# A change to a kernel

A Trainium2 kernel in raw Bass. Each change is traced through the code before it is run; then its result is given, and at the end why.

## The inputs

From the reference program:

~~~python
kernel_name = 'mk_macaron_d1_jaxref_r8_90a7e0'
_drawn_inputs = setup_inputs
def setup_inputs(seed: int=0):
    np.random.seed(seed)
    _w = jnp.asarray
    def _L0_attn_setup():
        import jax, jax.numpy as jnp
        import numpy as np
        N_HEAD = 16
        EPS = 1e-05
        ROPE_BASE = 10000.0
        key = jax.random.key(seed)
        ks = jax.random.split(key, 6)
        B, T, C = (2, 256, 128)
        s = 0.02
        return {'x': jax.random.normal(ks[0], (B, T, C), dtype=jnp.float32), 'wq': jax.random.normal(ks[1], (C, C), dtype=jnp.float32) * s, 'wk': jax.random.normal(ks[2], (C, C), dtype=jnp.float32) * s, 'wv': jax.random.normal(ks[3], (C, C), dtype=jnp.float32) * s, 'wproj': jax.random.normal(ks[4], (C, C), dtype=jnp.float32) * s, 'g_rms': jnp.ones((C // N_HEAD,), dtype=jnp.float32)}
    _L0_attn_in = _L0_attn_setup()
    def _L0_ffn_setup():
        import jax, jax.numpy as jnp
        import numpy as np
        D_MODEL, D_FF, N_EXP = (128, 512, 8)
        key = jax.random.key(seed)
        ks = jax.random.split(key, 8)
        s = lambda fan_in: 1.0 / np.sqrt(fan_in)
        x = jax.random.normal(ks[0], (4, 256, D_MODEL), dtype=jnp.float32)
        Wr = jax.random.uniform(ks[1], (N_EXP, D_MODEL), jnp.float32, -s(D_MODEL), s(D_MODEL))
        br = jax.random.uniform(ks[2], (N_EXP,), jnp.float32, -s(D_MODEL), s(D_MODEL))
        W1 = jax.random.uniform(ks[3], (N_EXP, D_FF, D_MODEL), jnp.float32, -s(D_MODEL), s(D_MODEL))
        b1 = jax.random.uniform(ks[4], (N_EXP, D_FF), jnp.float32, -s(D_MODEL), s(D_MODEL))
        W2 = jax.random.uniform(ks[5], (N_EXP, D_MODEL, D_FF), jnp.float32, -s(D_FF), s(D_FF))
        b2 = jax.random.uniform(ks[6], (N_EXP, D_MODEL), jnp.float32, -s(D_FF), s(D_FF))
        return {'x': x, 'Wr': Wr, 'br': br, 'W1': W1, 'b1': b1, 'W2': W2, 'b2': b2}
    _L0_ffn_in = _L0_ffn_setup()
    _d = {'L0_attn_x': _L0_attn_in['x'], 'L0_attn_wq': _L0_attn_in['wq'], 'L0_attn_wk': _L0_attn_in['wk'], 'L0_attn_wv': _L0_attn_in['wv'], 'L0_attn_wproj': _L0_attn_in['wproj'], 'L0_attn_g_rms': _L0_attn_in['g_rms'], 'L0_ffn_Wr': _L0_ffn_in['Wr'], 'L0_ffn_br': _L0_ffn_in['br'], 'L0_ffn_W1': _L0_ffn_in['W1'], 'L0_ffn_b1': _L0_ffn_in['b1'], 'L0_ffn_W2': _L0_ffn_in['W2'], 'L0_ffn_b2': _L0_ffn_in['b2']}
    _x0 = _d['L0_attn_x']
    _d['L0_attn_x'] = jax.random.normal(jax.random.fold_in(jax.random.key(seed), 1), (16, 256, 128), dtype=_x0.dtype)
    del _x0
    return _d
def setup_inputs(seed=0):
    import zlib
    import numpy as np
    out = dict(_drawn_inputs(seed))
    spreads = {'L0_attn_g_rms': (1.0, 0.6)}
    factors = {'L0_attn_wq': 6.196, 'L0_attn_wk': 8.0, 'L0_attn_wv': 5.443, 'L0_attn_wproj': 5.307}
    for name, (base, spread) in spreads.items():
        noise = np.random.default_rng([zlib.crc32(name.encode()), seed]).standard_normal(out[name].shape)
        drawn = base * np.exp(spread * noise) if base else spread * noise
        out[name] = jnp.asarray(drawn.astype(out[name].dtype))
    for name, factor in factors.items():
        out[name] = (out[name] * factor).astype(out[name].dtype)
    return out
~~~

## The kernel

This version passes the check below. Parts that the changes do not touch are left out, as marked.

~~~python
import concourse.bass as bass
from concourse import mybir
from contextlib import ExitStack
import numpy as np
P = 128
SEQ_TILES = 2
N_SEQ = 16
N_TILES = N_SEQ * SEQ_TILES
T = SEQ_TILES * P
N_HEAD = 16
HD = P // N_HEAD
N_EXP = 8
D_FF = 512
FC = D_FF // P
EPS = 1e-5
S_TILES = N_TILES + N_EXP - 1
N_PAIR = N_TILES // 2
CH = 4
N_CHUNK = N_TILES // CH
GH = 4
N_GRP = N_HEAD // GH
R_XS = 15
FIRST_XS = 7
R_WS = 3
R_YS = 6
LEAD = 5
SPLIT = 3 * HD
R_QK = 8
R_V = 5
MAX_LEAD = 6
QKT_LEAD = 7
FIRST = -20
GROUPS = (8, 16, N_TILES)
SINGLE, SECOND = GROUPS[0] + N_EXP - 1, GROUPS[1] + N_EXP - 1
TAIL_TILE = S_TILES - 6
RAMP_PE = {22: (-19, -18, -17), 23: (-16,), 24: (-15, -14), 25: (-13,), 26: (-12,), 27: (-11, -10), 29: (-9,), 31: (-8, -7)}
RAMP_ACT = dict(RAMP_PE)
RAMP_DVE = {21: (-20,), 24: (-19, -18, -17, -16), 25: (-15, -14, -13), 27: (-12, -11), 28: (-10,), 29: (-9,), 31: (-8,), 32: (-7,)}
RAMP_POOL = {23: (-20, -19, -18, -17, -16), 25: (-15, -14), 27: (-13, -12), 28: (-11, -10), 32: (-9, -8), 33: (-7,), 34: (-6, -5), 36: (-4,),
             37: (-3,), 38: (-2, -1)}
for RAMP_X in (RAMP_PE, RAMP_ACT, RAMP_DVE):
    RAMP_X.update({t: (t - S_TILES,) for t in range(TAIL_TILE, S_TILES)})
RAMP_END = 0
NORM_TILE = {19: 1, 22: 2, 26: 3}
INVERSE_TILE = {20: 1, 23: 2, 27: 3}
HIGH_TILE = {28: 0, 33: 1}
LOW_TILE = 30
GATHERS = {5: 2, 10: 2, 15: 0, 16: 0, 17: 0}
COPY_TILE = {SINGLE + 2: 0, SECOND + 3: 1}
NMAX_TILE = S_TILES - 4
TABLES_TILE = 12
WP_TURN, WP_ROUTER = SINGLE + 1, SINGLE + 2
EARLY_LOADS = {15: (0, 1), 16: (2,), 17: (3,), 18: (4,), 19: (5,), 20: (6,), 21: (7,), 24: (8,), 26: (9,), 28: (10,), 30: (11,),
               32: (12,), 33: (13,), 34: (14,), 35: (15,)}
N_LOT = 1 + N_CHUNK
ROW = P + 3
ROW_STEP = P + 16
CAP = N_TILES * P + P
R_X2 = 15
ROUTE_LOTS = ((0, 12), (12, 20), (20, 26), (26, 32))
LAST_LOT = len(ROUTE_LOTS) - 1
POOL_NORM_AT = {32: 0, 45: 1}
POOL_LOGITS_AT = {35: 0, 48: 1}
# ... lines 64 to 75 stand in the diff
TAIL = 65
FIRST_ROWS = 3
PAUSE = 352
LONG_PAUSE = 480
STORES_BEHIND = 8
LATE_LOADS = 3
DRAIN_FIRST = {1: (65,)}
DRAIN_SECOND = {2: (66, 67), 3: (68,)}
LAST = {"norm": 3, "inverse": 6, "logits": 4, "rank": 9}
XN_AT = {-20: 0, -16: 1, -10: 2, -8: 3, -2: 4}
GATHER_STEP = [0, 1, 2, 3, 4, 5, 6, 9, 10, 13, 14, 17, 18, 21, 22, 25]
def program(nc, x, wqkvT, wpT, g_rms, wrT, br, w1T, b1, w2T, b2,
            ident, before, ones, expert_rank, tile_start, rope_cos, rope_sin, out):
    F32, F32R, I32, BF16 = mybir.dt.float32, mybir.dt.float32r, mybir.dt.int32, mybir.dt.bfloat16
    ALU, ACT, AX = mybir.AluOpType, mybir.ActivationFunctionType, mybir.AxisListType.X
    ds = bass.ds
    rows = nc.dram_tensor("rows", [N_TILES * P, ROW_STEP], F32).ap()
    slots = nc.dram_tensor("slots", [N_EXP * CAP + P, ROW], F32).ap()
    mid = nc.dram_tensor("mid", [S_TILES * P, P], F32).ap()
    mid_first = nc.dram_tensor("mid_first", [SINGLE * P, P], F32).ap()
    mid_second = nc.dram_tensor("mid_second", [SECOND * P, P], F32).ap()
    x_tiles = x.rearrange("(j p) d -> p j d", p=P)
    row_tiles = rows.rearrange("(j p) d -> p j d", p=P)
    ctx = ExitStack()
    with ctx:
        def sb(name, shape, dt=F32):
            return ctx.enter_context(nc.sbuf_tensor(name, shape, dt))
        def pb(name, shape=(P, 512), dt=F32):
            return ctx.enter_context(nc.psum_tensor(name, list(shape), dt))
        def sem(name):
            return ctx.enter_context(nc.semaphore(name))
        XX = sb("XX", [P, N_TILES, ROW_STEP])
        X, Rstd, NegMr, Id = XX[:, :, 0:P], XX[:, :, P], XX[:, :, P + 1], XX[:, :, P + 2].bitcast(I32)
        XN = sb("XN", [P, 2 * SEQ_TILES, P])
        Sent = sb("Sent", [P, ROW])
        W2 = sb("W2", [P, N_EXP * D_FF])
        B2 = sb("B2", [P, N_EXP * P])
        B1rows = sb("B1rows", [N_EXP * FC, P])
        B1T = sb("B1T", [P, N_EXP * FC])
        Wqkv = sb("Wqkv", [P, 3 * P + N_EXP])
        WrC = Wqkv[:, 2 * P:2 * P + N_EXP]
        Wp = sb("Wp", [P, P + N_EXP])
        WpT = sb("WpT", [P, P])
        Unit = sb("Unit", [P, P])
        Wr = sb("Wr", [P, N_EXP])
        Wr32 = sb("Wr32", [P, 32])
        Br = sb("Br", [P, N_EXP])
        I = sb("I", [P, P])
        Before = sb("Before", [P, P])
        Ahead = sb("Ahead", [P, P], BF16)
        Ones = sb("Ones", [P, P], BF16)
        Ranks32 = sb("Ranks32", [P, 2, S_TILES], BF16)
        Fresh = sb("Fresh", [P, N_EXP, N_TILES], BF16)
        Rank = sb("Rank", [P, N_EXP])
        Start = sb("Start", [P, S_TILES])
        Region = sb("Region", [P, N_EXP])
        G8 = sb("G8", [P, HD])
        Cos = sb("Cos", [P, SEQ_TILES, HD])
        Sin = sb("Sin", [P, SEQ_TILES, HD])
        RopeA = sb("RopeA", [P, SEQ_TILES, 2, HD])
        RopeB = sb("RopeB", [P, SEQ_TILES, 2, HD])
        St = sb("St", [P, N_TILES, 6])
        Mean = sb("Mean", [P, N_TILES])
        Dm = sb("Dm", [P, N_TILES])
        Var = sb("Var", [P, N_TILES])
        LnVar = sb("LnVar", [P, N_TILES])
        Std = sb("Std", [P, N_TILES])
        XnT = sb("XnT", [P, 2, T])
        Lg = sb("Lg", [P, N_TILES, N_EXP])
        HotE = sb("HotE", [P, N_EXP, N_TILES])
        SeenE = sb("SeenE", [P, N_EXP, N_TILES], BF16)
        Hot, Seen = (e_major[:].rearrange("p e j -> p j e") for e_major in (HotE, SeenE))
        Mx = sb("Mx", [P, N_TILES])
        OneCol = sb("OneCol", [P, N_TILES])
        Eps = sb("Eps", [P, 1])
        Base = sb("Base", [P, N_EXP])
        Pad = sb("Pad", [P, N_EXP])
        PadI = sb("PadI", [P, N_EXP], I32)
# ... lines 154 to 160 left out
        SlotF = sb("SlotF", [P, N_TILES])
        SlotI = sb("SlotI", [P, N_TILES], I32)
# ... lines 163 to 172 left out
        Run = sb("Run", [P, len(ROUTE_LOTS), N_EXP], BF16)
        Place = sb("Place", [P, N_TILES, N_EXP])
# ... lines 175 to 233 left out
        step_done = sem("step_done")
# ... lines 235 to 253 left out
        lot_out = [sem(f"lot_out{i}") for i in range(len(ROUTE_LOTS))]
        lot_ready = sem("lot_ready")
        lg_terms = sem("lg_terms")
        lg_ready = sem("lg_ready")
# ... lines 258 to 261 left out
        totals_ready = sem("totals_ready")
# ... lines 263 to 318 left out
        LOT = [None, slice(0, 2), slice(2, CH)] + [slice(CH * c, CH * c + CH) for c in range(1, N_CHUNK)]
        LN = [slice(0, N_TILES)] + LOT[1:] + [slice(a, b) for a, b in ROUTE_LOTS]
# ... lines 321 to 332 left out
        HIGH, LOW = ((0, slice(0, 3, 2)), (1, slice(0, 2))), ((0, 1), (1, 2))
# ... lines 334 to 351 left out
        for n in range(FIRST, END):
# ... lines 353 to 365 left out
            if n in RANK_AT:
                use(6, "rank", RANK_AT[n])
        use(7, "rank", len(ROUTE_LOTS) - 1)
# ... lines 369 to 372 left out
        def emptied(*key):
            return EMPTIED[where[key][0]], where[key][1]
# ... lines 375 to 380 left out
        def qkT_copied(m):
            return emptied("qkT", m) if m < QKT_LEAD else (qkT_ready, m - QKT_LEAD + 1)
# ... lines 383 to 385 left out
        def rank_bank(i):
            return bank_of("rank", i)
# ... lines 388 to 401 left out
        def count(first, n, u):
            return len([t for t in range(first, n + 1) if t % R_YS == u])
        @block.sync
        def _(sp):
# ... lines 406 to 410 left out
            for dst, src in ((Before, before), (Br, br.partition_broadcast(P)),
                             (Rank, expert_rank), (Start, tile_start.rearrange("a t -> (a t)").partition_broadcast(P))):
# ... lines 413 to 425 left out
            def maxima_rows(b):
                sp.wait_ge(*emptied("nmaxT", b))
# ... lines 428 to 430 left out
            def late_loads():
# ... lines 432 to 435 left out
                for g in range(N_GRP):
                    for h in range(GH):
                        at = 2 * GH * HD * (g // 2) + 2 * HD * h + HD * (g % 2)
                        sp.dma_start(Wp[at:at + HD, 0:P], wpT[HD * (GH * g + h):HD * (GH * g + h + 1), :]).then_inc(wp_in, 16)
                sp.dma_start(slots[N_EXP * CAP:N_EXP * CAP + P, :], Sent[:]).then_inc(sent_out, 16)
            for s in range(S_TILES):
# ... lines 442 to 444 left out
                if s in COPY_TILE:
                    tiles, whole, more = ((SINGLE, mid_first, mid_second), (SECOND, mid_second, mid))[COPY_TILE[s]]
                    for u in range(R_YS):
                        sp.wait_ge(y_kept[u], 16 * count(0, tiles - 1, u))
# ... lines 449 to 465 left out
            def fetch_rows(t, first):
                sp.dma_start(Xs2[:, t % R_X2, :], slots[ds(first, P), :]).then_inc(x2_in[t % R_X2], 16)
            sp.wait_ge(offs_ready, 1)
            firsts = [first_row(t) for t in range(FIRST_ROWS)]
            for i in range(LAST_LOT):
                sp.wait_ge(lot_out[i], 16 * (ROUTE_LOTS[i][1] - ROUTE_LOTS[i][0]))
# ... lines 472 to 476 left out
            for e in range(N_EXP):
                first = sp.value_load(SentI[0:1, e:e + 1], min_val=0, max_val=N_EXP * CAP - P)
                sp.dma_start(slots[ds(first, P), :], Sent[:]).then_inc(sent_out, 16)
# ... lines 480 to 482 left out
            sp.wait_ge(lot_out[LAST_LOT], 16 * (ROUTE_LOTS[LAST_LOT][1] - ROUTE_LOTS[LAST_LOT][0]))
# ... lines 484 to 491 left out
        def _(pool):
# ... lines 493 to 537 left out
            def stored(tiles):
                for u in range(R_YS):
                    pool.wait_ge(y_kept[u], 16 * count(0, tiles - 1, u))
            def place(i, j):
                if j == ROUTE_LOTS[i][0]:
                    pool.wait_ge(lot_ready, i + 1)
                pool.indirect_dma_start(
                    slots, bass.IndirectOffsetOnAxis(ap=SlotI[:, j:j + 1], axis=0),
# ... lines 546 to 557 left out
            def fetch(j):
                whole, tiles = (mid_first, SINGLE) if j < GROUPS[0] else (mid_second, SECOND) if j < GROUPS[1] else (mid, S_TILES)
                pool.indirect_dma_start(
                    X[:, j, :], None, whole,
                    bass.IndirectOffsetOnAxis(ap=SlotI[:, j:j + 1], axis=0),
# ... lines 563 to 565 left out
            pool_logits = [*POOL_LOGITS_AT.values(), LAST_LOT]
# ... lines 567 to 585 left out
            def rope(b, tt):
                u = b % 2
                pool.wait_ge(*emptied(f"qkv{tt}", b))
# ... lines 589 to 602 left out
                if tt == 1:
                    j = SEQ_TILES * b
                    pool.wait_ge(std_ready, lot(j))
                    nc.gpsimd.tensor_tensor(Lg[:, j:j + SEQ_TILES, :], QkRaw[:, u, :, 2 * P:2 * P + N_EXP],
# ... lines 607 to 630 left out
            def lot_logits(i):
                r = slice(*ROUTE_LOTS[i])
                shape = [P, r.stop - r.start, N_EXP]
                pool.wait_ge(ln_rstd, N_LOT + 2 + i)
                nc.gpsimd.tensor_tensor(NegMr[:, r], Mean[:, r], Rstd[:, r], ALU.mult).then_inc(lg_terms, 1)
                pool.wait_ge(*emptied("proj", r.stop // SEQ_TILES - 1))
                nc.gpsimd.tensor_tensor(Lg[:, r], Lg[:, r], Rstd[:, r].unsqueeze(2).to_broadcast(shape), ALU.mult).then_inc(lg_terms, 1)
                pool.wait_ge(lg_terms, 2 * pool_logits.index(i) + 2)
                nc.gpsimd.tensor_scalar(NegMr[:, r], NegMr[:, r], -1.0, None, ALU.mult).then_inc(ln_shift, 1)
                nc.gpsimd.tensor_tensor(Lg[:, r], Lg[:, r], Br[:].unsqueeze(1).to_broadcast(shape), ALU.add).then_inc(lg_ready, 1)
            def step(n):
                if STATS_AT.get(n - 1, 0) >= POOL_LOTS:
                    lot_layernorm(STATS_AT[n - 1])
                if n in POOL_LOGITS_AT:
                    lot_logits(POOL_LOGITS_AT[n])
# ... lines 646 to 655 left out
                for k, j in enumerate(STORE_AT.get(n, ())):
                    pool.wait_ge(exp_ready, 2 * n + k)
                    place([i for i, (a, b) in enumerate(ROUTE_LOTS) if a <= j < b][0], j)
# ... lines 659 to 684 left out
            for t in range(S_TILES):
# ... lines 686 to 690 left out
                if t == STORES_BEHIND:
                    for j in range(*ROUTE_LOTS[LAST_LOT]):
                        place(LAST_LOT, j)
        @block.tensor
        def _(pe):
# ... lines 696 to 713 left out
            def totals():
                pe.wait_ge(totals_ready, 1)
                pe.wait_ge(after_ready, 3)
                first, second, every = (Seen[:, j - 1, :] for j in GROUPS)
                nc.tensor.matmul(PS[:, 3, 0:2 * N_EXP], Ones[:], Seen[:, GROUPS[0] - 1:GROUPS[1]:GROUPS[1] - GROUPS[0], :], start=True, stop=True)
                nc.tensor.matmul(PS[:, 3, 2 * N_EXP:3 * N_EXP], Ones[:], every, start=True, stop=True)
                nc.tensor.matmul(PS[:, 3, 3 * N_EXP:4 * N_EXP], Ahead[:], first, start=True, stop=True)
                for at, ahead, own in ((4, first, second), (5, second, every)):
                    nc.tensor.matmul(PS[:, 3, at * N_EXP:(at + 1) * N_EXP], After, ahead, start=True, stop=False)
                    last = nc.tensor.matmul(PS[:, 3, at * N_EXP:(at + 1) * N_EXP], Ahead[:], own, start=False, stop=True)
                last.then_inc(counts_ps, 1)
            def rank(i):
                bank = rank_bank(i)
                pe.wait_ge(*free("rank", i))
                pe.wait_ge(totals_ready, i + 2)
                if i:
                    nc.tensor.matmul(PS[:, bank, 0:N_EXP], Ones[:], Run[:, i - 1, :], start=True, stop=False)
                last = nc.tensor.matmul(PS[:, bank, 0:N_EXP], Ahead[:], Seen[:, ROUTE_LOTS[i][1] - 1, :], start=(i == 0), stop=True)
                last = nc.tensor.matmul(PS[:, bank, N_EXP:2 * N_EXP], Ones[:], Run[:, i, :], start=True, stop=True)
                last.then_inc(filled("rank", i)[0], 1)
# ... lines 734 to 743 left out
            def experts(k):
                K0 = k * S_TILES
                def x_transpose(t):
# ... lines 747 to 750 left out
                    elif n >= 2:
# ... lines 752 to 766 left out
                def down(t, e):
# ... lines 768 to 774 left out
                    elif n >= 2:
# ... lines 776 to 782 left out
                for t in range(S_TILES + 1):
# ... lines 784 to 792 left out
                    if k and t == LAST["rank"]:
                        rank(LAST_LOT)
# ... lines 795 to 810 left out
            def fill_const(count):
                for _ in range(count):
                    nc.tensor.matmul(PS[:, 7, :], Col[:, :, 0], Col[:].rearrange("p c i -> p (c i)").unsqueeze(1).to_broadcast([P, 2, 2 * P]),
                                     start=True, stop=True)
            def project_qkv(b, tt):
                if tt == 0:
                    pe.wait_ge(*emptied("turn", N_GRP * b - 17))
# ... lines 818 to 820 left out
            def qk_transpose(m):
                b, g = divmod(m, N_GRP)
                u = b % 2
                heads = slice(GH * g, GH * (g + 1))
# ... lines 825 to 835 left out
            def max_scores(m, pair):
# ... lines 837 to 845 left out
                elif pair == 1:
                    pe.wait_ge(smax_ready, 2 * m + 1)
                for tt in range(SEQ_TILES):
                    for h in (2 * pair, 2 * pair + 1):
                        rows = slice(32 * h, 32 * h + SPLIT)
# ... lines 851 to 859 left out
            def scores(m):
# ... lines 861 to 866 left out
                def products(heads):
                    for c in range(SEQ_TILES):
                        for h in heads:
                            rows = slice(32 * h, 32 * h + SPLIT + 1)
# ... lines 871 to 882 left out
            def values(m):
# ... lines 884 to 889 left out
                for c in range(SEQ_TILES):
                    for h in range(GH):
                        at = (GH * 32 + HD + 1) * g + 32 * h - (HD + 1) * (g % 2)
                        last = nc.tensor.matmul(PS[32 * h:32 * h + 32, 6, 0:T], weights[:, c, at:at + 32], Pt[:, m % 2, h, c, :],
# ... lines 894 to 896 left out
            def y_transpose(b):
                pe.wait_ge(*emptied("yu", 2 * b + 1))
                for tt in range(SEQ_TILES):
                    for p in range(2):
                        at = (2 * tt + p) * P
                        last = nc.tensor.transpose(PS[:, bank_of("yb", b), at:at + P], YuT[:, (2 * b + p) % N_GRP, tt * P:(tt + 1) * P], I[:])
                last.then_inc(filled("yb", b)[0], 1)
            def turn(n):
# ... lines 905 to 907 left out
                if b >= 0:
                    pe.wait_ge(*emptied("yb", b))
# ... lines 910 to 916 left out
            def project(b):
                pe.wait_ge(*emptied("turn", N_GRP * b + 7))
# ... lines 919 to 944 left out
            def step(n):
                if group(n):
                    scores(n)
                if n in RANK_AT:
                    rank(RANK_AT[n])
# ... lines 950 to 997 left out
            experts(0)
            for n in range(RAMP_END, TAIL):
                step(n)
            experts(1)
        @block.scalar
        def _(act):
# ... lines 1004 to 1023 left out
            def experts(k):
# ... lines 1025 to 1052 left out
                def run():
                    x_evacuate(0)
                    for t in range(S_TILES):
# ... lines 1056 to 1058 left out
                        first = not tail(K0 + t) and not (k and t in DRAIN_SECOND)
                        if first and t + 1 < S_TILES:
                            x_evacuate(t + 1)
                        relu(t)
                        if k and t == LAST["inverse"]:
                            inverse_deviation(N_LOT + len(ROUTE_LOTS))
                        if not first and t + 1 < S_TILES:
# ... lines 1066 to 1083 left out
                return begin, run
# ... lines 1085 to 1097 left out
            def max_copy(b):
# ... lines 1099 to 1101 left out
                nc.scalar.activation(NmaxT[:, b % 2, :], PS[:, bank_of("nmaxT", b), 0:T], ACT.Copy, bias=-1.0, scale=-1.0).then_inc(emptied("nmaxT", b)[0], 1)
# ... lines 1103 to 1118 left out
            def qkv_copy(b, tt):
# ... lines 1120 to 1124 left out
                copy(Vg[:, b % R_V, tt, :, 0:GH * 32].rearrange("p k (h r) -> p k h r", r=32)[:, :, :, 0:HD],
                     PS[:, bank_of(f"qkv{tt}", b), 2 * P + N_EXP:3 * P + N_EXP].rearrange("p (k h d) -> p k h d", k=N_GRP, d=HD)).then_inc(emptied(f"qkv{tt}", b)[0], 1)
# ... lines 1127 to 1207 left out
            begin, run = experts(0)
            begin()
            run()
            begin, run = experts(1)
# ... lines 1212 to 1215 left out
            run()
        @block.vector
        def _(dve):
            def link(ins):
                links[0] += 1
                ins.then_inc(step_done, 1)
                dve.wait_ge(step_done, links[0])
            links = [0]
# ... lines 1224 to 1247 left out
            def row_shift(i):
                r = slice(*ROUTE_LOTS[i - 1]) if i else slice(0, N_TILES)
# ... lines 1250 to 1252 left out
            def scaled_logits(r, logits):
                shape = [P, r.stop - r.start, N_EXP]
                link(tt_(Lg[:, r], logits, Rstd[:, r].unsqueeze(2).to_broadcast(shape), ALU.mult))
                link(tt_(Lg[:, r], Lg[:, r], Br[:].unsqueeze(1).to_broadcast(shape), ALU.add))
            def one_hot(r):
                shape = [P, r.stop - r.start, N_EXP]
                over_experts = lambda a: a.unsqueeze(2).to_broadcast(shape)
                ranks = Rank[:].unsqueeze(1).to_broadcast(shape)
                link(nc.vector.tensor_reduce(Mx[:, r], Lg[:, r], AX, ALU.max))
                link(tt_(Hot[:, r], Lg[:, r], over_experts(Mx[:, r]), ALU.is_ge))
                link(tt_(Lg[:, r], Hot[:, r], ranks, ALU.mult))
            def pick(r):
                shape = [P, r.stop - r.start, N_EXP]
                over_experts = lambda a: a.unsqueeze(2).to_broadcast(shape)
                ranks = Rank[:].unsqueeze(1).to_broadcast(shape)
                link(nc.vector.tensor_reduce(Mx[:, r], Lg[:, r], AX, ALU.max))
                link(tt_(Hot[:, r], ranks, over_experts(Mx[:, r]), ALU.is_equal))
            def seen(r):
                for e in range(N_EXP):
                    last = nc.vector.tensor_tensor_scan(Seen[:, r, e], OneCol[:, r], Hot[:, r, e], 0.0, ALU.mult, ALU.add)
                return last
            def slot_numbers(r, groups=()):
                shape = [P, r.stop - r.start, N_EXP]
                if groups:
                    a, b, c = groups
                    for k, (lo, hi) in enumerate(((0, a), (a, b), (b, c))):
                        last = tt_(Place[:, lo:hi], Seen[:, lo:hi], Bases[:, k].unsqueeze(1).to_broadcast([P, hi - lo, N_EXP]), ALU.add)
                    link(last)
                    past, far = [P, c - a, N_EXP], [P, c - b, N_EXP]
                    tt_(Lg[:, a:c], Place[:, a:c], Ends[:, 0].unsqueeze(1).to_broadcast(past), ALU.is_ge)
                    link(tt_(Far, Place[:, b:c], Limit[:].unsqueeze(1).to_broadcast(far), ALU.is_ge))
                    tt_(Lg[:, a:c], Lg[:, a:c], Jump[:, 0].unsqueeze(1).to_broadcast(past), ALU.mult)
                    link(tt_(Far, Far, Jump[:, 1].unsqueeze(1).to_broadcast(far), ALU.mult))
                    link(tt_(Place[:, a:c], Place[:, a:c], Lg[:, a:c], ALU.add))
                    link(tt_(Place[:, b:c], Place[:, b:c], Far, ALU.add))
                else:
                    link(tt_(Place[:, r], Seen[:, r], Base[:].unsqueeze(1).to_broadcast(shape), ALU.add))
                link(tt_(Place[:, r], Place[:, r], Hot[:, r], ALU.mult))
                link(nc.vector.tensor_reduce(SlotF[:, r], Place[:, r], AX, ALU.add))
                return nc.vector.tensor_copy(SlotI[:, r], SlotF[:, r])
# ... lines 1293 to 1297 left out
            def ends():
                link(nc.vector.tensor_tensor_scan(End[:], OneCol[:, 0:N_EXP], Pad[:], 0.0, ALU.mult, ALU.add))
            def tile_experts(a, b, into):
                shape = [P, b - a, N_EXP]
                link(tt_(ExpC[:, a:b], End[:].unsqueeze(1).to_broadcast(shape),
                         Start[:, 0:b - a].unsqueeze(2).to_broadcast(shape), ALU.is_le))
                link(nc.vector.tensor_reduce(ExpF[:, a:b], ExpC[:, a:b], AX, ALU.add))
                return ts_(into[:, a:b], ExpF[:, a:b], float(N_EXP - 1), None, ALU.min)
            def tile_offsets(a, b):
                shape = [P, b - a, N_EXP]
                link(tt_(ExpC[:, a:b], ExpC[:, a:b], Gap[:].unsqueeze(1).to_broadcast(shape), ALU.mult))
                link(nc.vector.tensor_reduce(OffF[:, a:b], ExpC[:, a:b], AX, ALU.add))
                link(tt_(OffF[:, a:b], OffF[:, a:b], Start[:, 0:b - a], ALU.add))
            def lot_logits(i):
                r = slice(*ROUTE_LOTS[i])
                row_shift(i + 1)
                dve.wait_ge(*emptied("proj", r.stop // SEQ_TILES - 1))
                scaled_logits(r, Lg[:, r])
            def lot_seen(i):
                a, b = ROUTE_LOTS[i]
                link(seen(slice(a, b)))
                if i == 0:
                    run = nc.vector.tensor_copy(Run[:, 0, :], Seen[:, b - 1, :])
                else:
                    run = tt_(Run[:, i, :], Run[:, i - 1, :], Seen[:, b - 1, :], ALU.add)
                run.then_inc(totals_ready, 1)
            def lot_take(i):
                rank = PS[:, rank_bank(i), 0:2 * N_EXP]
                dve.wait_ge(*filled("rank", i))
                if i == len(ROUTE_LOTS) - 1:
                    tt_(SentI[:], rank[:, N_EXP:2 * N_EXP], Region[:], ALU.add).then_inc(sent_ready, 1)
                if i:
                    link(nc.vector.tensor_copy(Counts[:], rank[:, N_EXP:2 * N_EXP]))
                nc.vector.scalar_tensor_tensor(out=Base[:], in0=rank[:, 0:N_EXP], scalar=-1.0, in1=Region[:],
                                               op0=ALU.add, op1=ALU.add).then_inc(emptied("rank", i)[0], 1)
            def lot_place(i):
                dve.wait_ge(*emptied("rank", i))
                slot_numbers(slice(*ROUTE_LOTS[i])).then_inc(lot_ready, 1)
# ... lines 1336 to 1346 left out
            def route():
                every = slice(0, N_TILES)
                for r in range(2):
                    half = slice(r * N_TILES // 2, (r + 1) * N_TILES // 2)
                    dve.wait_ge(logits_ps, r + 1)
                    last = tt_(Lg[:, half].rearrange("p (i u) e -> p u i e", u=CH),
# ... lines 1353 to 1357 left out
                link(tt_(Lg[:], Lg[:], Br[:].unsqueeze(1).to_broadcast([P, N_TILES, N_EXP]), ALU.add))
                one_hot(every)
                pick(every)
                dve.wait_ge(const_done, N_CONST)
                nc.vector.tensor_tensor_scan(SeenE[:].rearrange("p e j -> p (e j)"), Fresh[:].rearrange("p e j -> p (e j)"),
                                             HotE[:].rearrange("p e j -> p (e j)"), 0.0, ALU.mult, ALU.add).then_inc(totals_ready, 1)
# ... lines 1364 to 1370 left out
                link(nc.vector.tensor_tensor_scan(Ends[:].rearrange("p k e -> p (k e)"), OneCol[:, 0:3 * N_EXP],
                                                  Pads[:].rearrange("p k e -> p (k e)"), 0.0, ALU.mult, ALU.add))
                nc.vector.scalar_tensor_tensor(out=Base[:], in0=Ends[:, 0], scalar=-1.0, in1=Pads[:, 0],
# ... lines 1374 to 1376 left out
                tt_(Bases[:], PS[:, 3, 3 * N_EXP:6 * N_EXP].rearrange("p (k e) -> p k e", e=N_EXP),
                    Base[:].unsqueeze(1).to_broadcast([P, 3, N_EXP]), ALU.add)
                link(tt_(Jump[:], Jump[:], Ends[:, 0:2], ALU.subtract))
                link(slot_numbers(every, GROUPS))
                ts_(Mod[:], SlotI[:], P - 1, None, ALU.bitwise_and)
                link(ts_(Div[:], SlotI[:], P.bit_length() - 1, None, ALU.logical_shift_right))
# ... lines 1383 to 1388 left out
                tt_(AtTile[:], Tile[:].unsqueeze(1).to_broadcast(wide), pairs(DivF[:]).to_broadcast(wide), ALU.is_equal).then_inc(at_tile, 1)
# ... lines 1390 to 1392 left out
                for b in (slice(c, c + COL_TILES // 2) for c in range(0, N_PAIR, COL_TILES // 2)):
                    tt_(AtCol[:, b], Col[:].unsqueeze(1).to_broadcast(half),
                        pairs(ModF[:])[:, b].to_broadcast(half), ALU.is_equal).then_inc(at_col, 1)
                dve.wait_ge(tok_ps, 1)
                link(nc.vector.tensor_reduce(TokF[:], PS[:, 3, 0:2 * S_TILES].rearrange("p (a t) -> p t a", a=2), AX, ALU.add))
# ... lines 1398 to 1402 left out
                link(nc.vector.tensor_reduce(ExpF[:], ExpC2, AX, ALU.add))
# ... lines 1404 to 1408 left out
            def experts(k):
# ... lines 1410 to 1438 left out
                def output(t):
# ... lines 1440 to 1442 left out
                    if not k and n >= R_YS:
                        dve.wait_ge(y_kept[n % R_YS], 16 * count(0, n - R_YS, n % R_YS))
# ... lines 1445 to 1450 left out
                for t in range(S_TILES + 1):
                    if not k and tail(t):
                        maxima(t - TAIL_TILE, 0)
                    elif t < S_TILES:
# ... lines 1455 to 1496 left out
                        g_same = G8[:, a:a + half].unsqueeze(1).to_broadcast(wide)
                        g_swap = G8[:, c:c + half].unsqueeze(1).to_broadcast(wide)
                        nc.vector.scalar_tensor_tensor(out=RopeA[:, :, qk, a:a + half], in0=Cos[:, :, a:a + half],
                                                       scalar=scale, in1=g_same, op0=ALU.mult, op1=ALU.mult)
                        last = nc.vector.scalar_tensor_tensor(out=RopeB[:, :, qk, a:a + half], in0=Sin[:, :, a:a + half],
                                                              scalar=scale, in1=g_swap, op0=ALU.mult, op1=ALU.mult)
                last.then_inc(tables_ready, 1)
                dve.wait_ge(tables_ready, 1)
            def xn(b):
                dve.wait_ge(ln_rstd, lot(SEQ_TILES * b) + 1)
                if b >= 2:
                    dve.wait_ge(*filled("turn", N_GRP * (b - 2) - 17))
                for j in range(SEQ_TILES * b, SEQ_TILES * (b + 1)):
                    last = nc.vector.scalar_tensor_tensor(out=XN[:, j % (2 * SEQ_TILES), :], in0=X[:, j, :], scalar=Mean[:, j:j + 1],
                                                          in1=Rstd[:, j:j + 1].to_broadcast([P, P]),
                                                          op0=ALU.subtract, op1=ALU.mult)
                last.then_inc(xn_seq, 1)
            def sums(b):
                u = b % 2
                dve.wait_ge(*emptied("qkv1", b))
                if b >= 2:
                    dve.wait_ge(rr_ready, b - 1)
                nc.vector.tensor_reduce(Ss[:, u], Sq[:, u].rearrange("p q t (h d) -> p (q t h) d", d=HD),
                                        AX, ALU.add).then_inc(ss_ready, 1)
            def normalise(b):
                u = b % 2
                dve.wait_ge(rr_ready, b + 1)
                dve.wait_ge(rot_ready, SEQ_TILES * (b + 1))
                if b >= 2:
                    dve.wait_ge(hl_ready, b - 1)
                n = SEQ_TILES * 2 * N_HEAD
                tt_(Rn[:, u], Rot[:, u].rearrange("p q t (h d) -> p (q t h) d", d=HD),
                    Rr[:, u].unsqueeze(2).to_broadcast([P, n, HD]), ALU.mult).then_inc(rn_ready, 1)
            def low(b):
                u, n = b % 2, SEQ_TILES * N_HEAD
                dve.wait_ge(hi_ready, b + 1)
                for qk, lo in LOW:
                    hl = HL[:, u, qk].rearrange("p t h s d -> p (t h) s d")
                    last = tt_(hl[:, :, lo, :], Rn[:, u, n * qk:n * qk + n], hl[:, :, 0, :].bitcast(F32), ALU.subtract)
                last.then_inc(hl_ready, 1)
            def maxima(m, pair):
                b, g = divmod(m, N_GRP)
                dve.wait_ge(smax_ps, 2 * m + pair + 1)
                if b >= 2:
                    dve.wait_ge(*filled("nmaxT", b - 2))
                at = 64 * pair + g
                nc.vector.tensor_reduce(Smax[:, b % 2, :, at:at + 33:32].rearrange("p t h -> p h t"),
                                        PS[:, max_bank(m, pair):max_bank(m, pair) + 2, :].rearrange("p h (t s) -> p h t s", s=T),
                                        AX, ALU.max).then_inc(smax_ready, 1)
            def y_normalise(b):
                dve.wait_ge(*filled("yb", b))
                yb = PS[:, 7, :].rearrange("p (n r) -> p n r", r=32)[:, :, 0:2 * (HD + 1)].rearrange("p n (j r) -> p n j r", j=2)
                nc.vector.reciprocal(Rden[:], yb[:, :, :, HD]).then_inc(rden_ready, 1)
                dve.wait_ge(rden_ready, b + 1)
                if b >= 1:
                    dve.wait_ge(*filled("turn", N_GRP * (b - 1) + 7))
                tt_(Yn[:].rearrange("p t (n j d) -> p (t n) j d", j=2, d=HD), yb[:, :, :, 0:HD],
                    Rden[:].unsqueeze(3).to_broadcast([P, SEQ_TILES * N_HEAD // 2, 2, HD]), ALU.mult)\
                    .then_inc(emptied7, 1)
            def residual(b):
                dve.wait_ge(*filled("proj", b))
                xs = X[:, SEQ_TILES * b:SEQ_TILES * (b + 1), :]
                ps = PS[:, bank_of("proj", b), 0:SEQ_TILES * (P + N_EXP)].rearrange("p (t d) -> p t d", d=P + N_EXP)
                lg = Lg[:, SEQ_TILES * b:SEQ_TILES * (b + 1), :]
                dve.wait_ge(logit_in, b + 1)
                tt_(xs, ps[:, :, 0:P], xs, ALU.add)
                tt_(lg, ps[:, :, P:P + N_EXP], lg, ALU.add).then_inc(emptied("proj", b)[0], 1)
            def residual_stats(b):
                dve.wait_ge(*emptied("proj", b))
                stats(slice(SEQ_TILES * b, SEQ_TILES * b + SEQ_TILES), stats_done)
            def small_take(n):
                if seq(n, -5) >= 0:
                    y_normalise(seq(n, -5))
                if seq(n, -8) >= 0:
                    residual(seq(n, -8))
                    if not late(n + 1):
                        residual_stats(seq(n, -8))
            def step(n):
                if n in RANK_AT:
# ... lines 1576 to 1581 stand in the diff
                    residual_stats(seq(n - 1, -8))
                if group(n + MAX_LEAD):
                    maxima(n + MAX_LEAD, 1)
                if n < 0:
                    if n in XN_AT:
                        xn(XN_AT[n])
                elif seq(n, 20) >= 0:
                    xn(seq(n, 20))
                if late(n):
                    small_take(n)
                if n in STATS_AT:
                    reload(STATS_AT[n])
                    if STATS_AT[n] < POOL_LOTS:
                        layernorm(STATS_AT[n])
                if seq(n, 13) >= 0:
                    sums(seq(n, 13))
                if n in PLACE_AT:
                    lot_place(PLACE_AT[n])
                if n in NORM_AT:
# ... lines 1601 to 1618 stand in the diff
                tiles = slice(FULL, S_TILES)
                shape, wide = [P, r.stop - r.start, N_EXP], [P, S_TILES - FULL, N_EXP]
                ranks = Rank[:].unsqueeze(1).to_broadcast(shape)
                largest = Mx[:, r].unsqueeze(2).to_broadcast(shape)
                rank = PS[:, rank_bank(i), 0:2 * N_EXP]
                shift = P.bit_length() - 1
                def settled():
                    dve.wait_ge(step_done, links[0])
                def mark(ins):
                    links[0] += 1
                    ins.then_inc(step_done, 1)
                if (t, place) == (7, 0):
                    dve.wait_ge(lg_ready, len(POOL_LOGITS_AT) + 1)
                    mark(nc.vector.tensor_reduce(Mx[:, r], Lg[:, r], AX, ALU.max))
                if (t, place) == (7, 1):
                    settled()
                    mark(tt_(Hot[:, r], Lg[:, r], largest, ALU.is_ge))
                if (t, place) == (7, 2):
                    settled()
                    mark(tt_(Lg[:, r], Hot[:, r], ranks, ALU.mult))
                if (t, place) == (7, 3):
                    settled()
                    mark(nc.vector.tensor_reduce(Mx[:, r], Lg[:, r], AX, ALU.max))
                if (t, place) == (8, 0):
                    settled()
                    mark(tt_(Hot[:, r], ranks, largest, ALU.is_equal))
                if (t, place) == (8, 1):
                    settled()
                    for e in range(N_EXP // 2):
                        nc.vector.tensor_tensor_scan(Seen[:, r, e], OneCol[:, r], Hot[:, r, e], 0.0, ALU.mult, ALU.add)
                if (t, place) == (8, 2):
                    for e in range(N_EXP // 2, N_EXP):
                        last = nc.vector.tensor_tensor_scan(Seen[:, r, e], OneCol[:, r], Hot[:, r, e], 0.0, ALU.mult, ALU.add)
                    mark(last)
                if (t, place) == (8, 3):
                    settled()
                    tt_(Run[:, i, :], Run[:, i - 1, :], Seen[:, r.stop - 1, :], ALU.add).then_inc(totals_ready, 1)
                if (t, place) == (9, 0):
                    dve.wait_ge(*filled("rank", i))
                    tt_(SentI[:], rank[:, N_EXP:2 * N_EXP], Region[:], ALU.add).then_inc(sent_ready, 1)
                    mark(nc.vector.tensor_copy(Counts[:], rank[:, N_EXP:2 * N_EXP]))
                    nc.vector.scalar_tensor_tensor(out=Base[:], in0=rank[:, 0:N_EXP], scalar=-1.0, in1=Region[:],
                                                   op0=ALU.add, op1=ALU.add).then_inc(emptied("rank", i)[0], 1)
                if (t, place) == (9, 1):
                    dve.wait_ge(*emptied("rank", i))
                    mark(tt_(Place[:, r], Seen[:, r], Base[:].unsqueeze(1).to_broadcast(shape), ALU.add))
                if (t, place) == (9, 2):
                    settled()
                    mark(tt_(Place[:, r], Place[:, r], Hot[:, r], ALU.mult))
                if (t, place) == (9, 3):
                    settled()
                    mark(nc.vector.tensor_reduce(SlotF[:, r], Place[:, r], AX, ALU.add))
                if (t, place) == (10, 0):
                    settled()
                    nc.vector.tensor_copy(SlotI[:, r], SlotF[:, r]).then_inc(lot_ready, 1)
                if (t, place) == (10, 1):
                    mark(ts_(PadI[:], Counts[:], float(P - 1), None, ALU.add))
                    mark(tt_(Gap[:], Done[:, 1:N_EXP + 1], Done[:, 0:N_EXP], ALU.subtract))
                if (t, place) == (10, 2):
                    settled()
                    mark(ts_(PadI[:], PadI[:], shift, shift, ALU.logical_shift_right, ALU.logical_shift_left))
                if (t, place) == (11, 0):
                    settled()
                    mark(nc.vector.tensor_copy(Pad[:], PadI[:]))
                if (t, place) == (11, 1):
                    settled()
                    mark(tt_(Pad[:], Pad[:], Done[:, 0:N_EXP], ALU.subtract))
                if (t, place) == (11, 2):
                    settled()
                    mark(nc.vector.tensor_tensor_scan(End[:], OneCol[:, 0:N_EXP], Pad[:], 0.0, ALU.mult, ALU.add))
                    mark(tt_(Gap[:], Gap[:], Pad[:], ALU.subtract))
                if (t, place) == (12, 0):
                    settled()
                    mark(tt_(ExpC[:, tiles], End[:].unsqueeze(1).to_broadcast(wide),
                             Start[:, 0:S_TILES - FULL].unsqueeze(2).to_broadcast(wide), ALU.is_le))
                    mark(ts_(Gap[:], Gap[:], float(CAP), None, ALU.add))
                if (t, place) == (12, 1):
                    settled()
                    mark(nc.vector.tensor_reduce(ExpF[:, tiles], ExpC[:, tiles], AX, ALU.add))
# ... lines 1698 to 1701 left out
                if (t, place) == (13, 0):
                    settled()
                    mark(nc.vector.tensor_reduce(OffF[:, tiles], ExpC[:, tiles], AX, ALU.add))
# ... lines 1705 to 1713 left out
            link(nc.vector.memset(OneCol[:], 1.0))
# ... lines 1715 to 1718 left out
            for c in range(N_CHUNK):
                dve.wait_ge(x_in[c], 16)
                stats(slice(CH * c, CH * c + CH), stats_done)
# ... lines 1722 to 1725 left out
            experts(0)
# ... lines 1727 to 1729 left out
            experts(1)
def kernel(**inputs):
# ... lines 1732 to 1763 left out
    args = [nc.dram_tensor(n, v.shape, mybir.dt.from_np(v.dtype), kind="ExternalInput").ap() for n, v in arrays.items()]
# ... lines 1765 to 1768 left out
~~~

## The check

Each version is built for the chip and then run in the instruction-level simulator with its race detector on. The run must end, and the outputs must be finite and agree with the reference within bounds. A version can fail by a data race, a semaphore race, a deadlock, NaN or inf, wrong values, a read of memory that it has not written, or a refusal by the build. The simulator fills memory that was never written with NaN and refuses most reads of bytes that still belong to an earlier tile. The race detector takes semaphore waits and drains, with what follows from them, as order. Queue order serves between TensorE's matmuls and transposes, except in the row-tile case below; on another engine it does not order a compute instruction's write after an earlier compute instruction's read, whatever the distance. It also counts as data races, when nothing orders them, two engines on one PSUM bank and 32-partition quadrant, reads included; two matmuls from different row tiles of one tiling mode into one bank and quadrant; and two Pool instructions in which different Q7 cores both read or both write the same 16 partitions, the cores being counted from each operand's start partition. A wait on an engine's compute instruction covers its earlier compute instructions. Most reads of SBUF or PSUM bytes last written under another tensor's name are refused, padding included.

## Change 1, to the kernel above

~~~diff
--- before.py
+++ after.py
@@ -64,12 +64,13 @@
 NORM_AT = {56: 2}
 INVERSE_AT = {34: 0, 47: 1, 57: 2}
 LOGITS_AT = {57: 2}
-HOT_AT = {37: 0, 49: 1, 57: 2}
-PICK_AT = {38: 0, 50: 1, 57: 2}
-SEEN_AT = {38: 0, 50: 1, 57: 2}
-RANK_AT = {41: 0, 53: 1, 59: 2}
-PLACE_AT = {42: 0, 54: 1, 59: 2}
-STORE_AT = {43 + j: (j,) for j in range(12)} | {55: (12, 13), 56: (14, 15), 57: (16,), 58: (17, 18), 59: (19,),
+ROUTE_AT = {57: 2}
+RANK_AT = {43: 0, 55: 1, 59: 2}
+PLACE_AT = {59: 2}
+PIECES = "largest", "hot", "ranked", "first", "picked", "seen_low", "seen_high", "run", "placed", "chosen", "slot", "number"
+PIECE_AT = {at: (i, piece) for i, n in ((0, 37), (1, 49))
+            for at, piece in zip([(n + k // 2, k % 2) for k in range(9)] + [(n + 6, 1), (n + 7, 0), (n + 7, 1)], PIECES)}
+STORE_AT = {45 + j: (j,) for j in range(12)} | {57: (12, 13), 58: (14, 15, 16), 59: (17, 18, 19),
                                                 60: (20, 21), 61: (22, 23), 62: (24, 25)}
 TABLE_AT = 60
 FULL = ROUTE_LOTS[LAST_LOT - 1][1] - N_EXP + 1
@@ -1576,6 +1577,8 @@
                     lot_take(RANK_AT[n])
                 if group(n + MAX_LEAD) and n >= 0:
                     maxima(n + MAX_LEAD, 0)
+                if (n, 0) in PIECE_AT:
+                    lot_piece(*PIECE_AT[n, 0])
                 if not late(n):
                     small_take(n)
                 if late(n) and seq(n - 1, -8) >= 0:
@@ -1601,18 +1604,59 @@
                     layernorm(N_LOT + 1 + NORM_AT[n])
                 if n in LOGITS_AT:
                     lot_logits(LOGITS_AT[n])
-                if n in HOT_AT:
-                    if HOT_AT[n] < len(POOL_LOGITS_AT):
-                        dve.wait_ge(lg_ready, HOT_AT[n] + 1)
-                    one_hot(slice(*ROUTE_LOTS[HOT_AT[n]]))
-                if n in PICK_AT:
-                    pick(slice(*ROUTE_LOTS[PICK_AT[n]]))
-                if n in SEEN_AT:
-                    lot_seen(SEEN_AT[n])
+                if n in ROUTE_AT:
+                    one_hot(slice(*ROUTE_LOTS[ROUTE_AT[n]]))
+                    pick(slice(*ROUTE_LOTS[ROUTE_AT[n]]))
+                    lot_seen(ROUTE_AT[n])
                 if norm_seq(n) >= 0:
                     normalise(norm_seq(n))
+                if (n, 1) in PIECE_AT:
+                    lot_piece(*PIECE_AT[n, 1])
                 if n == TABLE_AT:
                     full_table()
+            def lot_piece(i, piece):
+                r = slice(*ROUTE_LOTS[i])
+                shape = [P, r.stop - r.start, N_EXP]
+                ranks = Rank[:].unsqueeze(1).to_broadcast(shape)
+                largest = Mx[:, r].unsqueeze(2).to_broadcast(shape)
+                def count(experts):
+                    for e in experts:
+                        last = nc.vector.tensor_tensor_scan(Seen[:, r, e], OneCol[:, r], Hot[:, r, e], 0.0, ALU.mult, ALU.add)
+                    return last
+                if piece == "largest":
+                    dve.wait_ge(lg_ready, i + 1)
+                elif piece == "placed":
+                    dve.wait_ge(*emptied("rank", i))
+                else:
+                    dve.wait_ge(step_done, links[0])
+                if piece == "largest" or piece == "first":
+                    ins = nc.vector.tensor_reduce(Mx[:, r], Lg[:, r], AX, ALU.max)
+                elif piece == "hot":
+                    ins = tt_(Hot[:, r], Lg[:, r], largest, ALU.is_ge)
+                elif piece == "ranked":
+                    ins = tt_(Lg[:, r], Hot[:, r], ranks, ALU.mult)
+                elif piece == "picked":
+                    ins = tt_(Hot[:, r], ranks, largest, ALU.is_equal)
+                elif piece == "seen_low":
+                    ins = count(range(N_EXP // 2))
+                elif piece == "seen_high":
+                    ins = count(range(N_EXP // 2, N_EXP))
+                elif piece == "placed":
+                    ins = tt_(Place[:, r], Seen[:, r], Base[:].unsqueeze(1).to_broadcast(shape), ALU.add)
+                elif piece == "chosen":
+                    ins = tt_(Place[:, r], Place[:, r], Hot[:, r], ALU.mult)
+                elif piece == "slot":
+                    ins = nc.vector.tensor_reduce(SlotF[:, r], Place[:, r], AX, ALU.add)
+                if piece == "run":
+                    if i == 0:
+                        nc.vector.tensor_copy(Run[:, 0, :], Seen[:, r.stop - 1, :]).then_inc(totals_ready, 1)
+                    else:
+                        tt_(Run[:, i, :], Run[:, i - 1, :], Seen[:, r.stop - 1, :], ALU.add).then_inc(totals_ready, 1)
+                elif piece == "number":
+                    nc.vector.tensor_copy(SlotI[:, r], SlotF[:, r]).then_inc(lot_ready, 1)
+                else:
+                    links[0] += 1
+                    ins.then_inc(step_done, 1)
             def last_lot(t, place):
                 i = LAST_LOT
                 r = slice(*ROUTE_LOTS[i])
~~~

### Trace

1. Hunks in order.
 - Constants: `HOT_AT`, `PICK_AT` and `SEEN_AT` become `ROUTE_AT = {57: 2}`. `RANK_AT` moves from 41/53 to 43/55. `PLACE_AT` keeps lot 2 only. `PIECES` and `PIECE_AT` are new, and `STORE_AT` moves from 43 to 45 for lot 0, with lot 1 regrouped over 57 to 59.
 - `step`, first insertion: `lot_piece` for place 0, after `lot_take` and `maxima(..., 0)`.
 - `step`, second hunk: lot 2 runs through `ROUTE_AT`; place 1 pieces follow `normalise`.
 - New `lot_piece`: touches `Mx`, `Hot`, `Lg`, `Seen`, `Run`, `Place`, `SlotF`, `SlotI`; semaphores `lg_ready`, `step_done`, `totals_ready`, `lot_ready`, and the emptied count of the rank bank.

2. `PIECE_AT` by hand. `[(n + k // 2, k % 2) for k in range(9)]` gives nine places: (n,0), (n,1), (n+1,0), (n+1,1), (n+2,0), (n+2,1), (n+3,0), (n+3,1), (n+4,0). Then come (n+6,1), (n+7,0), (n+7,1), twelve in all. `PIECES` has twelve names, so `zip` drops none.
 For n = 37: largest (37,0), hot (37,1), ranked (38,0), first (38,1), picked (39,0), seen_low (39,1), seen_high (40,0), run (40,1), placed (41,0), chosen (43,1), slot (44,0), number (44,1).
 For n = 49: run is at (52,1), placed at (53,0), chosen at (55,1), number at (56,1).

3. First pieces of lot 0. "largest" executes `dve.wait_ge(lg_ready, i + 1)`, that is 1. Pool's `lot_logits(0)` runs at step 35 through `POOL_LOGITS_AT` and its last instruction does `.then_inc(lg_ready, 1)`. Its own `pool.wait_ge(lg_terms, 2 * pool_logits.index(i) + 2)` orders its two products. The reduction over `Lg[:, 0:12]` therefore has its data.

4. Do "hot" through "seen_high" see each other's results? Each takes the branch `dve.wait_ge(step_done, links[0])`, and each producer does `links[0] += 1` and `ins.then_inc(step_done, 1)`. "hot" reads `Mx` after "largest"; "ranked" overwrites `Lg` after "hot" read it; "first" overwrites `Mx` after "hot"; "picked" overwrites `Hot` after "ranked" read it. Any `link` between pieces raises `links[0]` with the semaphore in step, so the wait still covers the earlier piece. All `step_done` increments shown come from the vector engine.

5. Scans. "seen_low" writes experts 0 to 3 and marks only the last scan; "seen_high" writes 4 to 7 after a wait. "run" waits for the mark of "seen_high", which covers the earlier scans on that engine, then copies `Seen[:, r.stop - 1, :]`, row 11, into `Run[:, 0, :]`. It raises `totals_ready`. `route()` gave 1, so lot 0 makes it 2, which is what the PE's `pe.wait_ge(totals_ready, i + 2)` asks for i = 0. No shape or operand here differs from the removed `one_hot`, `pick` and `lot_seen`.

6. "placed" of lot 0 at (41,0). It executes `dve.wait_ge(*emptied("rank", i))` with i = 0, then reads `Base`. Who raises that semaphore? In `lot_take`, the instruction that writes `Base` ends with `.then_inc(emptied("rank", i)[0], 1)`. `lot_take` is called from `step` as `lot_take(RANK_AT[n])`, under `if n in RANK_AT:`. With `RANK_AT = {43: 0, 55: 1, 59: 2}` that call for lot 0 is in step 43 of the same vector block. Step 41 stands before step 43 in its instruction stream.
 The vector engine thus waits at step 41 for an increment attached to its own instruction two steps later.

7. Could another increment meet the wait? `emptied(*key)` returns `EMPTIED[where[key][0]], where[key][1]`, a per-bank semaphore and a count. The use list registers `use(6, "rank", RANK_AT[n])` at the step of `RANK_AT`, now 43, so rank 0 stands behind the bank-6 uses of earlier steps. The lines that number uses are left out. The same pair serves as the completion of this very use: `lot_place` and the last lot's (9,1) wait on it before reading `Base`. A count that earlier uses could reach would not serve that.
 Later uses of bank 6, such as `values`, come after rank 0 in the PE's step order, and reaching them early would require the bank to be free of rank 0, which only `lot_take(0)` frees. The guard in `values` itself is in left-out lines.

8. Does the other side run ahead and help? The PE at step 43 can issue `rank(0)`, since `totals_ready` is 2 after step 40. That raises `filled("rank", 0)`, not the emptied count. The vector engine would consume it at `dve.wait_ge(*filled("rank", i))` inside `lot_take`, which lies past the stuck wait. The PE then starves on `smax_ready`, which the vector engine no longer raises. Pool's `place(0, j)` waits on `lot_ready` 1, raised by "number" at (44,1), and never gets it.

9. Lot 1 has the same shape: placed at (53,0), `lot_take(1)` at step 55. It is never reached.

10. Remaining places. The stores move to 45, after number at 44; Pool also waits on `lot_ready`, so their order would hold. `chosen`, `slot` and `number` after (43,1) wait on `step_done`, and `Place` is written by "placed" first. Lot 2's `ROUTE_AT` drops the `lg_ready` wait, but the old wait was taken only for `HOT_AT[n] < len(POOL_LOGITS_AT)`, false for lot 2, whose logits the vector engine's own `lot_logits(2)` links at step 57. No new buffer is allocated.

11. Weighing. Steps 3 to 5 order their accesses by semaphore waits, so nothing earlier than step 41 appears faulty. The wait of "placed" ahead of the `lot_take` that satisfies it is independent of timing. The forecast is a deadlock: the vector engine stops in step 41 and the other engines stop behind it. The only reservation is the left-out numbering of bank uses; were the count reachable early, a stale `Base` would be read instead.

Verdict before the run: it deadlocks (chance of passing: 3 in 100).

### Result

The version deadlocked.

~~~text
DeadlockException: Deadlock detected!
simulate(): machine quiescent with 43 timeline(s) still parked — deadlock:
  core 0 I-11199: parked on SemWait { wait: SyncWait { sync_type: semaphore, id: 221, ant_name: Some("filled6"), wait_mode: sem_ge_imm, wait_value: Some(48), wait_reg: None }, receive_overhead_ns: 4 }
  core 0 I-14625: parked on SemWait { wait: SyncWait { sync_type: semaphore, id: 222, ant_name: Some("emptied6"), wait_mode: sem_ge_imm, wait_value: Some(50), wait_reg: None }, receive_overhead_ns: 7 }
  core 0 I-1870: parked on SemWait { wait: SyncWait { sync_type: semaphore, id: 232, ant_name: Some("rn_ready"), wait_mode: sem_ge_imm, wait_value: Some(14), wait_reg: None }, receive_overhead_ns: 8 }
  core 0 I-253: parked on SemWait { wait: SyncWait { sync_type: semaphore, id: 222, ant_name: Some("emptied6"), wait_mode: sem_ge_imm, wait_value: Some(49), wait_reg: None }, receive_overhead_ns: 0 }
  core 0 I-6564: parked on SemWait { wait: SyncWait { sync_type: semaphore, id: 244, ant_name: Some("smax_ready"), wait_mode: sem_ge_imm, wait_value: Some(96), wait_reg: None }, receive_overhead_ns: 29 }
[cut]
~~~

## Trying a fix

Step 6 found it: "placed" at (41,0) precedes `lot_take(0)`. The parked `smax_ready` 96 fits, since `maxima(47, 1)` follows it. One `emptied6` line is likely this wait. Lots 0 and 1 share the slip; (n + 6, 0) follows `lot_take` and precedes "chosen".

~~~diff
--- before.py
+++ after.py
@@ -70,5 +70,5 @@
 PIECES = "largest", "hot", "ranked", "first", "picked", "seen_low", "seen_high", "run", "placed", "chosen", "slot", "number"
 PIECE_AT = {at: (i, piece) for i, n in ((0, 37), (1, 49))
-            for at, piece in zip([(n + k // 2, k % 2) for k in range(9)] + [(n + 6, 1), (n + 7, 0), (n + 7, 1)], PIECES)}
+            for at, piece in zip([(n + k // 2, k % 2) for k in range(8)] + [(n + 6, 0), (n + 6, 1), (n + 7, 0), (n + 7, 1)], PIECES)}
 STORE_AT = {45 + j: (j,) for j in range(12)} | {57: (12, 13), 58: (14, 15, 16), 59: (17, 18, 19),
                                                 60: (20, 21), 61: (22, 23), 62: (24, 25)}
~~~

Places stay twelve, so `zip` drops no piece. In steps 43 and 55 `lot_take` now raises the emptied count before "placed" waits for it, and "chosen" follows at place 1. Numbers at (44,1) and (56,1) still precede the stores at 45 and 57. The risk is a fault hidden behind the stop: the regrouped stores wait for `exp_ready` up to 120, and the left-out bank numbering moved with `RANK_AT`. Neither looks likely to fail. Chance of passing: 88 in 100.

The patched version passed the check.

The run confirms that the order of `lot_take` and "placed" was the fault and that no other one was hidden behind it in the simulator; the patched version was not run on a chip. The patch cures it without a new wait, for lots 0 and 1 in one line. All twelve pieces stay, but "placed" now shares its step with `lot_take`. The printed code shows no other place to mend.

## Why change 1 failed

The deciding rule, from the code, is that an in-order stream cannot pass a wait met only by its own later instruction. Before the change, `lot_place` held the same wait, but `PLACE_AT` ran it at 42 and 54, after `lot_take` at 41 and 53. A chip would hang too: the Trainium skill's page on hangs lists unsatisfiable semaphore waits.

The trace in hindsight. Step 6 decided it, after step 2 placed "placed" at (41,0). Step 8's "The PE at step 43 can issue `rank(0)`" stays unproved and is doubtful: a wait for `filled6` 48 was parked beside the `emptied6` waits, so the PE likely stopped before that fill.

Step 7 rested on left-out numbering of bank uses. The deadlock settles its doubt, and step 11's reservation about a stale `Base`: no earlier use met the count. Step 9's second instance, lot 1, was never reached in the failing run; the patched version has its "placed" at (55,0), after `lot_take(1)` in the same step. Its pass also bears out step 10 on the moved stores.

To carry over. When a change splits a routine into pieces placed by a step table, compute each piece's step and its place within the step, and check that every wait whose count only an instruction of the same engine can complete stands after that instruction.
